# A change to a kernel

A Trainium2 kernel in raw Bass. Each change is traced through the code before it is run; then its result is given, and at the end why.

## The inputs

From the reference program:

~~~python
kernel_name = 'mk_recurrent_d1_jaxref_r8_d03f1b'
_drawn_inputs = setup_inputs
def setup_inputs(seed: int=0):
    np.random.seed(seed)
    _w = jnp.asarray
    def _L0_attn_setup():
        import jax, jax.numpy as jnp
        import numpy as np
        B, SQ, H = (2, 256, 256)
        NH = 16
        HN = H // NH
        key = jax.random.key(seed)
        ks = jax.random.split(key, 6)
        query = jax.random.normal(ks[0], (B, SQ, H), dtype=jnp.float32)
        k_in = jax.random.normal(ks[1], (B, SQ, H), dtype=jnp.float32)
        v_in = jax.random.normal(ks[2], (B, SQ, H), dtype=jnp.float32)
        Wqkv = jax.random.normal(ks[3], (3 * H, H), dtype=jnp.float32) * (1.0 / np.sqrt(H))
        Wproj = jax.random.normal(ks[4], (H, H), dtype=jnp.float32) * (1.0 / np.sqrt(H))
        bproj = jnp.zeros((H,), dtype=jnp.float32)
        return {'query': query, 'key': k_in, 'value': v_in, 'Wqkv': Wqkv, 'Wproj': Wproj, 'bproj': bproj}
    _L0_attn_in = _L0_attn_setup()
    def _L0_ffn_setup():
        import jax, jax.numpy as jnp
        import numpy as np
        L, N, E, H, K = (256, 8, 256, 1024, 8)
        key = jax.random.key(seed)
        ks = jax.random.split(key, 6)
        return {'x': jax.random.normal(ks[0], (L, N, E), dtype=jnp.float32), 'proj1': jax.random.normal(ks[1], (H, E), dtype=jnp.float32) * 0.02, 'proj1_bias': jax.random.normal(ks[2], (H,), dtype=jnp.float32) * 0.02, 'proj2': jax.random.normal(ks[3], (E, H), dtype=jnp.float32) * 0.02, 'proj2_bias': jax.random.normal(ks[4], (E,), dtype=jnp.float32) * 0.02, 'gate_w': jax.random.normal(ks[5], (E, K), dtype=jnp.float32)}
    _L0_ffn_in = _L0_ffn_setup()
    _d = {'L0_attn_query': _L0_attn_in['query'], 'L0_attn_key': _L0_attn_in['key'], 'L0_attn_value': _L0_attn_in['value'], 'L0_attn_Wqkv': _L0_attn_in['Wqkv'], 'L0_attn_Wproj': _L0_attn_in['Wproj'], 'L0_attn_bproj': _L0_attn_in['bproj'], 'L0_ffn_proj1': _L0_ffn_in['proj1'], 'L0_ffn_proj1_bias': _L0_ffn_in['proj1_bias'], 'L0_ffn_proj2': _L0_ffn_in['proj2'], 'L0_ffn_proj2_bias': _L0_ffn_in['proj2_bias'], 'L0_ffn_gate_w': _L0_ffn_in['gate_w']}
    _x0 = _d['L0_attn_query']
    _d['L0_attn_query'] = jax.random.normal(jax.random.fold_in(jax.random.key(seed), 1), (4, 256, 256), dtype=_x0.dtype)
    del _x0
    return _d
def setup_inputs(seed=0):
    import zlib
    import numpy as np
    out = dict(_drawn_inputs(seed))
    spreads = {'L0_attn_bproj': (0.0, 2.0)}
    factors = {'L0_attn_Wqkv': 6.253,
     'L0_attn_Wproj': 6.218,
     'L0_ffn_proj1': 5.661,
     'L0_ffn_proj1_bias': 8.0,
     'L0_ffn_proj2': 4.859,
     'L0_ffn_proj2_bias': 8.0}
    for name, (base, spread) in spreads.items():
        noise = np.random.default_rng([zlib.crc32(name.encode()), seed]).standard_normal(out[name].shape)
        drawn = base * np.exp(spread * noise) if base else spread * noise
        out[name] = jnp.asarray(drawn.astype(out[name].dtype))
    for name, factor in factors.items():
        out[name] = (out[name] * factor).astype(out[name].dtype)
    return out
~~~

## The kernel

This version passes the check below. Parts that the changes do not touch are left out, as marked.

~~~python
import concourse.bass as bass
from concourse import mybir
from contextlib import ExitStack
B, SQ, E = 4, 256, 256
NH, HN = 16, 16
F = 1024
P = 128
TOK = B * SQ
TT = TOK // P
HALF = TOK // 2
KC = E // P
FC = F // P
EPS = 1e-5
SCALE = HN ** -0.5
HP = NH // 2
GROUPS = B * 4
STK = 48
STM = STK + 2
WARM = 5
EARLY = TT // 2
ON_POOL = (2, 3, 4, 5, 6)
BY_ACT = (4, 6)
VW = HN + 1
TOGETHER = [(0, 1, 2), (3, 4, 5), (6, 7, 8), (9,), (10, 11)]
SPOTS = {("F2", 4): (6, 0), ("F2", 5): (7, 0), ("F2", 6): (6, 0), ("F2", 7): (7, 0),
         ("PV", 0): (6, 0), ("PV", 1): (6, 1), ("PV", 2): (7, 0), ("PV", 3): (7, 0), ("PV", 4): (7, 1), ("PV", 5): (6, 0),
         ("PV", 6): (6, 0), ("PV", 7): (6, 1), ("PV", 8): (7, 0), ("PV", 9): (7, 0), ("PV", 10): (6, 0), ("PV", 11): (6, 1),
         ("PV", 12): (6, 0), ("PV", 13): (2, 0), ("PV", 14): (3, 0), ("PV", 15): (7, 0),
         ("PJ", 0): (6, 0), ("PJ", 1): (6, 1), ("PJ", 2): (7, 0), ("PJ", 3): (7, 1), ("PJ", 4): (6, 0), ("PJ", 5): (5, 0),
         ("PJ", 6): (4, 0), ("PJ", 7): (0, 0)}
BESIDE = {("PV", 1): ("PV", 0), ("PV", 4): ("PV", 3), ("PV", 7): ("PV", 6), ("PV", 11): ("PV", 10),
          ("PJ", 1): ("PJ", 0), ("PJ", 3): ("PJ", 2)}
LAST = GROUPS - B
CHUNKS = (0, 2, 1, 3)
PAIRS = ([(j, b) for half in range(2) for j in range(2) for b in (2 * half, 2 * half + 1)]
         + [(j, b) for j in range(2, 4) for b in range(B)])
def build_order():
    order = [("XT", 0)] + 2 * [("KEEP", 7)]
    order += [("QA", i, a, b) for a, b in ((0, 0), (1, 0), (0, 1)) for i in (0, 1)]
    order += [("QA", i, a, b) for a, b in ((0, 0), (0, 1)) for i in (2, 3)]
    order += [("XT", 1)] + [("QA", i, 1, 0) for i in (2, 3)]
    order += [("QK", 0, i) for i in CHUNKS]
    order += [("XT", 2), ("V", 0, 0), ("XT", 3), ("V", 0, 1)] + [("QK", 1, i) for i in CHUNKS]
    ffn = [("F2", u, part) for u in range(TT) for part in range(4)]
    filler = [("F1", n) for n in range(FC)] + [("V", 1, p) for p in range(2)]
    filler += ffn[:4 * TT // 2] + [("F1", n) for n in range(FC, 2 * FC)]
    units = [("S", w) for w in range(2 * GROUPS)]
    for ahead in (4, 2, 3, 3, 4, 4, 4, 3, 2, 3, 2):
        order += [filler.pop(0) for _ in range(ahead)] + [units.pop(0) for _ in range(min(3, len(units)))]
    assert not filler and not units
    for j in range(HP // 2):
        order.insert(order.index(("S", 2 * PAIRS.index((j, B - 1)) + 1)) + 1, ("MT", j))
    def st(n):
        return [("ST", w) for w in range(3 * n, min(3 * n + 3, 2 * GROUPS))]
    def f2(u, *parts):
        return [("F2", u, part) for part in parts]
    def pv(*groups):
        return [("PV", g) for g in groups]
    def pj(*tiles):
        return [("PJ", u, kc) for u in tiles for kc in range(KC)]
    def fin(*tiles):
        return [("FIN", u) for u in tiles]
    order += f2(4, 0, 1) + st(0) + f2(4, 2, 3) + f2(5, 0) + st(1) + f2(5, 1, 2, 3) + st(2) + pv(0, 1, 2)
    order += st(3) + [("TURN", 0, 0)] + f2(6, 0, 1, 2, 3) + st(4) + pv(3, 4, 5)
    order += st(5) + [("TURN", 1, 0), ("TURN", 0, 1)] + f2(7, 0, 1, 2, 3) + st(6) + pv(6, 7, 8)
    order += st(7) + [("TURN", 1, 1), ("GATE",)] + pj(0, 1) + fin(0, 1) + pv(9) + st(8) + pv(10, 11)
    order += st(9) + [("TURN", 0, 2)] + pj(2, 3) + [("TURN", 1, 2)] + fin(2, 3) + st(10) + pv(12, 13, 14, 15) + pj(4) + fin(4)
    return order + pj(5) + [("PJ", 6, 0), ("PJ", 7, 0), ("FIN", 5), ("PJ", 6, 1), ("FIN", 6), ("PJ", 7, 1), ("FIN", 7)]
def layer_kernel(nc, x, wqkv, w1, b1, w2, b2, wp, bp, out):
    f32, f32r = mybir.dt.float32, mybir.dt.float32r
    ALU, ACT, AX = mybir.AluOpType, mybir.ActivationFunctionType, mybir.AxisListType
    order = build_order()
    def steps(*kinds):
        return [s for s in order if s[0] in kinds]
    ctx = ExitStack()
    with ctx:
        def sem(name):
            return ctx.enter_context(nc.semaphore(name))
        slab = 53184
        arena = ctx.enter_context(nc.sbuf_tensor("arena", [P, slab], f32))
        base = nc.sbuf_base - slab * 4
        used = [0]
        def at(name, shape, dtype, where=None):
            size = 4
            for n in shape[1:]:
                size *= n
            if where is None:
                where = used[0]
                used[0] += (size + 31) // 32 * 32
                assert used[0] <= slab * 4, (name, used[0])
            return nc.alloc_sbuf_tensor_at(name, shape, dtype, offset=base + where)
        KB = 1024
        hT_at = used[0]
        hTh = at("hTh", [P, FC, HALF], f32r)
        hTl_at = used[0]
        hTl = at("hTl", [P, FC, HALF], f32r)
# ... lines 97 to 100 left out
        PT = at("PT", [P, 4, 2, 2, SQ], f32, stage_at)
# ... lines 102 to 110 left out
        xTh = at("xTh", [P, KC, TOK], f32r)
        xTl_at = used[0]
        xTl = at("xTl", [P, KC, TOK], f32r)
        xb = at("xb", [P, TT, E], f32, xTh_at)
        fin = at("fin", [P, 4, E], f32, xTl_at)
# ... lines 116 to 118 left out
        w1h = at("w1h", [P, KC, F], f32r)
        PT_more = at("PT_more", [P, 2, 2, 2, SQ], f32, w1h_at)
        w1l_at = used[0]
        w1l = at("w1l", [P, KC, F], f32r)
# ... lines 123 to 125 left out
        w2s = at("w2s", [P, FC, 2, E], f32r)
# ... lines 127 to 129 left out
        wqh = at("wqh", [P, 3, KC, E], f32r)
        wql_at = used[0]
        wql = at("wql", [P, 3, KC, E], f32r)
        wqkv_raw = at("wqkv_raw", [P, 3, KC, E], f32, hTl_at)
        gate = at("gate", [P, TT, E], f32, wq_at)
        yh = at("yh", [P, 2, E], f32, wq_at + 8 * KB)
        th = at("th", [P, 2, E], f32, wq_at + 10 * KB)
        VA = at("VA", [P, TT, NH, VW], f32)
# ... lines 138 to 153 left out
        bank = ctx.enter_context(nc.psum_tensor("bank", [P, 8, HALF], f32))
# ... lines 155 to 161 left out
        wqk_hi, wqk_lo, wv_hi, wv_lo, w1_hi, w1_lo, w2_hi, w2_lo = (
            sem(n) for n in ("wqk_hi", "wqk_lo", "wv_hi", "wv_lo", "w1_hi", "w1_lo", "w2_hi", "w2_lo"))
# ... lines 164 to 167 left out
        v_made, v_out, f1_made, gelu_done = sem("v_made"), sem("v_out"), sem("f1_made"), sem("gelu_done")
        h_hi, h_lo, warm_set = sem("h_hi"), sem("h_lo"), sem("warm_set")
        stacked = [[sem(f"stacked{h}{q}") for q in range(2)] for h in range(2)]
        ones_rows = sem("ones_rows")
        s_made, max_done, st_made, exp_done = sem("s_made"), sem("max_done"), sem("st_made"), sem("exp_done")
        mt_done, m_hi, m_lo = sem("mt_done"), sem("m_hi"), sem("m_lo")
        m_rows = [sem(f"m_rows{j}") for j in range(HP // 2)]
# ... lines 175 to 177 left out
        f2_made, f2_out, b2_half, yh_side, yh_done, yh_part, yh_pool, th_done, gate_done, gate_part, gate_pool, bg_done, xb_done = (
            sem(n) for n in ("f2_made", "f2_out", "b2_half", "yh_side", "yh_done", "yh_part", "yh_pool", "th_done",
                              "gate_done", "gate_part",
                              "gate_pool", "bg_done", "xb_done"))
        pj_made, gated, fin_done, fin_pool = sem("pj_made"), sem("gated"), sem("fin_done"), sem("fin_pool")
        first_f1 = order.index(("F1", 0))
        def banks():
            home, free, taken, turn, count = {}, {}, {}, 0, {}
            for n, s in enumerate(order):
                kind = s[0]
                if kind in ("MT", "GATE", "TURN", "FIN", "KEEP"):
                    continue
                if kind == "QA":
                    home[s] = (4 + s[1],)
                    continue
                if kind == "F2" and s[1] < EARLY and s[2] > 0:
                    continue
                late = s[:2] in SPOTS
                if kind == "XT":
                    home[s] = (2 * (s[1] % 2), 2 * (s[1] % 2) + 1)
                elif kind == "S":
                    home[s] = (2 * (s[1] % 3), 2 * (s[1] % 3) + 1)
                elif kind == "ST":
                    home[s] = (2 * ((s[1] + 2) % 3), 2 * ((s[1] + 2) % 3) + 1)
                elif late:
                    home[s] = (SPOTS[s[:2]][0],)
                else:
                    home[s] = (4 + turn % 4,) if n < first_f1 else (6 + turn % 2,)
                    turn += 1
                beside = BESIDE.get(s[:2])
                free[s] = list(dict.fromkeys(w for k in home[s] for who, w in taken.get(k, ()) if who != beside))
                whole = not late or kind == "PV" or s[2] == (KC - 1 if kind == "PJ" else 3)
                if whole:
                    count[kind] = count.get(kind, 0) + 1
                done = {"XT": xt_lo, "QK": qk_lo, "V": v_out, "F1": gelu_done, "F2": yh_done if late else f2_out,
                        "S": max_done, "ST": exp_done, "PV": cd_out, "PJ": gated}[kind]
                for k in home[s]:
                    taken[k] = [e for e in taken.get(k, ()) if e[0] == beside]
                    if whole:
                        value = count[kind] * (KC if kind == "XT" else 1) - (EARLY if kind == "F2" and late else 0)
                        taken[k].append((s[:2], (done, value)))
            return home, free
        home, free = banks()
        def bank_of(*s):
            return bank[:, home[s][0], :]
        def spot(kind, n):
            k, half = SPOTS[kind, n]
            return bank[:, k, half * E:(half + 1) * E]
        def exp_of(w):
            place = w % 8
            return PT[:, place] if place < 4 else PT_more[:, place - 4] if place < 6 else PT_last[:, place - 6]
        def sums_of(u):
            return gate[:, EARLY + 2 * (u % 2):EARLY + 2 * (u % 2) + 2]
        def scores_of(*s):
            return bank[:, home[s][0]:home[s][0] + 2, :].rearrange("p a (q c) -> p a q c", q=2)
        def ctx_of(j):
            return ctxT_last if j == HP // 2 - 1 else ctxT
        def quarter(w, c, q):
            return w[:, c].rearrange("p k (q g r) -> p k q g r", q=2, r=4)[:, :, q]
        def as_loaded(c, q):
            return wqkv_raw[:, c].rearrange("p k (g q r) -> p k g q r", q=2, r=4)[:, :, :, q]
        out_t = out.rearrange("(b p t) e -> p b t e", p=P, t=2)
        def store(engine, queue, u):
            if u in ON_POOL:
                engine.wait_ge(fin_pool, ON_POOL.index(u) + 1)
            else:
                engine.wait_ge(fin_done, u + 1 - len([n for n in ON_POOL if n < u]))
            queue.dma_start(out_t[:, u // 2, u % 2, :], fin[:, u % 4, :]).then_inc(stored[u], 16)
        def halves_of(g):
            kc, odd = divmod(g % B, 2)
            return ctxn[:, kc, :].rearrange("p (c r) -> p c r", r=32)[:, :, HN * odd:HN * (odd + 1)]
        def by_rows(n):
            return cd[:, n, :].rearrange("p (c r) -> p c r", r=32)
# ... lines 251 to 304 left out
        def _(pool):
# ... lines 306 to 312 left out
            def rsqrt(b):
                pool.wait_ge(veps_done, b + 1)
                nc.gpsimd.tensor_tensor(rstd[:, 2 * b:2 * b + 2], veps[:, 2 * b:2 * b + 2],
                                        mhalf[:, 2 * b:2 * b + 2], ALU.pow).then_inc(rstd_done, 1)
# ... lines 317 to 348 left out
            def split_maxima(j):
                pool.wait_ge(mt_done, j + 1)
                nc.gpsimd.tensor_copy(mm[:, j, 0, :], mt[:, j, :]).then_inc(m_hi, 1)
                pool.wait_ge(m_hi, j + 1)
                nc.gpsimd.tensor_tensor(mm[:, j, 1, :], mt[:, j, :], mm[:, j, 0, :].bitcast(f32),
                                        ALU.subtract).then_inc(m_lo, 1)
# ... lines 355 to 376 left out
            def add_bias(u):
                if u < EARLY:
                    pool.wait_ge(gate_pool, u + 1)
                else:
                    pool.wait_ge(gate_done, u - EARLY + 1)
                if u >= 2:
                    pool.wait_ge(xb_done, u - 1)
                nc.gpsimd.tensor_tensor(bg[:, u % 2, :], gate[:, u, :], bps[:], ALU.mult).then_inc(bg_done, 1)
                pool.wait_ge(bg_done, u + 1)
                nc.gpsimd.tensor_tensor(xb[:, u, :], xb[:, u, :], bg[:, u % 2, :], ALU.add).then_inc(xb_done, 1)
            n_gate = 0
            for s in order[order.index(("ST", 0)):]:
# ... lines 389 to 402 left out
                if s[0] == "FIN" and s[1] in ON_POOL:
                    u = s[1]
                    pool.wait_ge(gated, u + 1)
                    pool.wait_ge(xb_done, u + 1)
                    nc.gpsimd.tensor_tensor(fin[:, u % 4, :], fin[:, u % 4, :], xb[:, u, :], ALU.add).then_inc(fin_pool, 1)
                last = 4 if s == ("ST", 0) else s[1] if s[0] == "F2" and s[2] == 3 else TT if s[0] == "GATE" else 0
                while n_gate < last:
                    add_bias(n_gate)
                    n_gate += 1
        @block.scalar
        def _(act):
            act.wait_ge(warm_set, 1)
            nc.scalar.activation(rc[0:1, 0, 0:1], warm[0:1, 0:1], ACT.Gelu)
            def high_wqk(c):
                act.wait_ge(wqkv_in[c], 16)
                for q in range(2):
                    nc.scalar.activation(quarter(wqh, c, q), as_loaded(c, q), ACT.Copy).then_inc(wqk_hi, 1)
            high_wqk(0)
            n_qk = n_v = n_f1 = late = 0
            for s in order:
                if s[0] == "XT":
                    b = s[1]
                    act.wait_ge(xt_made, b + 1)
                    for kc in range(KC):
                        nc.scalar.activation(xTh[:, kc, b * SQ:(b + 1) * SQ], bank[:, home[("XT", b)][kc], 0:SQ],
# ... lines 428 to 432 left out
                elif s[0] == "QK":
# ... lines 434 to 438 left out
                    if n_qk in (2, 4):
                        act.wait_ge(w1_in, 16)
                        kc = n_qk // 2 - 1
                        nc.scalar.activation(w1h[:, kc, :], w1_raw[:, kc, :], ACT.Copy).then_inc(w1_hi, 1)
                elif s[0] == "V":
                    h, p = s[1:]
                    act.wait_ge(v_made, n_v + 1)
                    tt = 4 * h + 2 * p
                    nc.scalar.activation(VA[:, tt:tt + 2, :, 0:HN],
                                         bank_of(*s).rearrange("p (t n d) -> p t n d", t=2, d=HN),
                                         ACT.Copy).then_inc(v_out, 1)
                    n_v += 1
                elif s[0] == "F1":
# ... lines 452 to 461 left out
                    if n_f1 == FC + 6:
                        act.wait_ge(wp_in, 128)
                        act.wait_ge(stacked[1][0], 192)
                        act.wait_ge(stacked[1][1], 192)
                        nc.scalar.activation(wph[:], wps[:], ACT.Copy).then_inc(wp_hi, 1)
                    act.wait_ge(f1_made, n_f1 + 1)
                    nc.scalar.activation(hG[:, f, :], bank_of(*s), ACT.Gelu,
                                         bias=b1s[:, f:f + 1]).then_inc(gelu_done, 1)
                    n_f1 += 1
                    act.wait_ge(gelu_done, n_f1)
                    nc.scalar.activation(hTh[:, f, :], hG[:, f, :], ACT.Copy).then_inc(h_hi, 1)
                elif s[0] == "ST":
# ... lines 474 to 480 left out
                    if w >= 8:
                        act.wait_ge(pv_made, (w - 8) // 2 + 1)
                    nc.scalar.activation(exp_of(w), scores_of(*s), ACT.Exp).then_inc(exp_done, 1)
                    if late and w % 3 == 2:
                        act.wait_ge(yh_done, late - EARLY + 1)
                        if late >= EARLY + 2:
                            act.wait_ge(gate_done, late - EARLY - 1)
                        else:
                            act.wait_ge(gate_pool, late - 1)
                        nc.scalar.activation(th[:, late % 2, :], yh[:, late % 2, :], ACT.Tanh).then_inc(th_done, 1)
                        late = 0
                elif s[0] == "F2" and s[2] == 3 and s[1] < EARLY:
                    u = s[1]
                    if u == 0:
                        act.wait_ge(v_made, 4)
                    act.wait_ge(f2_made, u + 1)
                    if u >= 2:
                        act.wait_ge(gate_pool, u - 1)
                    nc.scalar.activation(sums_of(u).rearrange("p a e -> p (a e)"), bank_of("F2", u, 0), ACT.Copy,
                                         scale=0.5).then_inc(f2_out, 1)
                    act.wait_ge(yh_pool, u + 1)
                    nc.scalar.activation(th[:, u % 2, :], sums_of(u)[:, 0], ACT.Tanh).then_inc(th_done, 1)
                elif s[0] == "F2" and s[2] == 3:
                    late = s[1]
            for u in BY_ACT:
                store(act, act, u)
        @block.vector
        def _(dve):
            def norm_stats(b):
                dve.wait_ge(x_in[b], 16)
                for t in (2 * b, 2 * b + 1):
                    nc.vector.bn_stats(stats[:, t, :], xs[:, t, :]).then_inc(stats_done, 1)
            def norm_eps(b):
                for t in (2 * b, 2 * b + 1):
                    dve.wait_ge(stats_done, t + 1)
                    nc.vector.bn_aggr(mv[:, t, :], stats[:, t, :]).then_inc(mv_done, 1)
                dve.wait_ge(mv_done, 2 * b + 2)
                nc.vector.tensor_scalar_add(veps[:, 2 * b:2 * b + 2], mv[:, 2 * b:2 * b + 2, 1],
                                            EPS).then_inc(veps_done, 1)
            def norm_apply(b):
                dve.wait_ge(rstd_done, b + 1)
                for t in (2 * b, 2 * b + 1):
                    nc.vector.tensor_scalar(xs[:, t, :], xs[:, t, :], mv[:, t, 0:1], rstd[:, t:t + 1],
                                            ALU.subtract, ALU.mult).then_inc(xn_done, 1)
            def turn_back(g):
                j, kc = g // B, g % B // 2
                if g < LAST:
                    dve.wait_ge(norm_done, g + 1)
                else:
                    dve.wait_ge(norm_pool, g - LAST + 1)
                if 1 <= j < HP // 2 - 1:
                    dve.wait_ge(ct_lo, KC * (j - 1) + kc + 1)
                nc.vector.transpose(ctx_of(j)[:, kc, :], ctxn[:, kc, :]).then_inc(turned, 1)
            def finish_gate(u):
                dve.wait_ge(gate_pool, EARLY)
                dve.wait_ge(yh_done, u - EARLY + 1)
                dve.wait_ge(th_done, u + 1)
                nc.vector.scalar_tensor_tensor(gate[:, u, :], th[:, u % 2, :], 1.0, yh[:, u % 2, :],
                                               ALU.add, ALU.mult).then_inc(gate_done, 1)
# ... lines 540 to 550 left out
            for s in order:
# ... lines 552 to 556 left out
                        nc.vector.tensor_tensor(xTl[:, kc, cols], bank[:, home[("XT", b)][kc], 0:SQ],
                                                xTh[:, kc, cols].bitcast(f32), ALU.subtract).then_inc(xt_lo, 1)
# ... lines 559 to 620 left out
                                                ALU.mult).then_inc(norm_done, 1)
                        if odd:
                            turn_back(g)
                elif s[0] == "F2" and s[2] == 3 and s[1] >= EARLY:
                    u = s[1]
                    if u == EARLY:
                        dve.wait_ge(b2_half, 1)
                    dve.wait_ge(f2_made, u + 1)
                    if u >= EARLY + 2:
                        dve.wait_ge(gate_done, u - EARLY - 1)
                    else:
                        dve.wait_ge(gate_pool, u - 1)
                    nc.vector.scalar_tensor_tensor(yh[:, u % 2, :], bank_of("F2", u, 0)[:, E:2 * E], 0.5, b2s[:],
                                                   ALU.mult, ALU.add).then_inc(yh_side, 1)
                    dve.wait_ge(yh_side, u - EARLY + 1)
                    nc.vector.scalar_tensor_tensor(yh[:, u % 2, :], bank_of("F2", u, 0)[:, 0:E], 0.5, yh[:, u % 2, :],
                                                   ALU.mult, ALU.add).then_inc(yh_done, 1)
                    if u > EARLY:
                        finish_gate(u - 1)
                elif s[0] == "GATE":
                    finish_gate(TT - 1)
                elif s[0] == "TURN":
                    kc, j = s[1:]
                    dve.wait_ge(ct_hi, KC * j + kc + 1)
# ... lines 645 to 655 left out
                    nc.vector.tensor_tensor(fin[:, u % 4, :] if u < TT - 1 else spot("PJ", u), spot("PJ", u),
                                            gate[:, u, :], ALU.mult).then_inc(gated, 1)
# ... lines 658 to 665 left out
                    nc.vector.tensor_tensor(fin[:, u % 4, :], fin[:, u % 4, :] if u < TT - 1 else spot("PJ", u),
                                            xb[:, u, :], ALU.add).then_inc(fin_done, 1)
        @block.tensor
        def _(pe):
            def product(dst, lhs, rhs, chunks, first=True, last=True, rhs_hi=None, lhs_lo=None, rhs_lo=None,
                        passes=((0, 0), (1, 0), (0, 1))):
                todo = [(kc, a, b) for a, b in passes for kc in chunks]
                for n, (kc, a, b) in enumerate(todo):
                    if rhs_hi and (a, b) == (0, 0):
                        pe.wait_ge(rhs_hi[0], rhs_hi[1] + kc + 1)
                    if rhs_lo and (a, b) == (0, 1):
                        pe.wait_ge(rhs_lo[0], rhs_lo[1] + kc + 1)
                    if lhs_lo and (a, b, kc) == (1, 0, chunks[0]):
                        pe.wait_ge(*lhs_lo)
                    m = nc.tensor.matmul(dst, lhs(kc, a), rhs(kc, b), start=first and n == 0,
                                         stop=last and n == len(todo) - 1)
                return m
            def wait_free(s):
                for done, value in free[s]:
                    pe.wait_ge(done, value)
            def warm_up():
                for _ in range(WARM):
                    nc.tensor.matmul(bank[:, 7, 0:HALF // 2], warm[:, 0:P], warm[:], start=True, stop=True)
            def project(s, at, width, **passes):
                i = s[2]
                cols = slice(at, at + width)
                seen = KC * (cols.stop // SQ - 1)
                return product(bank_of(*s)[:, at % HALF:at % HALF + width],
                               lambda kc, a: (wqh, wql)[a][:, i // 2, kc, (i % 2) * P:(i % 2 + 1) * P],
                               lambda kc, a: (xTh, xTl)[a][:, kc, cols], range(KC),
                               rhs_hi=(xt_hi, seen), lhs_lo=(wqk_lo, i + 1), rhs_lo=(xt_lo, seen), **passes)
            pe.wait_ge(warm_set, 1)
            warm_up()
            pe.wait_ge(ident_ready, 1)
            for s in order:
                if s[0] == "XT":
                    b = s[1]
                    wait_free(s)
# ... lines 704 to 706 left out
                            last = nc.tensor.transpose(bank[:, home[("XT", b)][kc], 0:SQ][:, t * P:(t + 1) * P],
                                                       xs[:, 2 * b + t, kc * P:(kc + 1) * P], ident[:])
# ... lines 709 to 715 left out
                elif s[0] == "QK":
                    h, i = s[1:]
                    pe.wait_ge(wqk_hi, i + 1)
                    wait_free(s)
                    last = project(s, h * HALF + (SQ if h == 0 else 0), SQ if h == 0 else HALF)
                    last.then_inc(qk_made, 1)
                elif s[0] == "V":
                    h, p = s[1:]
                    pe.wait_ge(wv_lo, 1)
                    wait_free(s)
                    for t in range(2):
                        c = (4 * h + 2 * p + t) * P
                        last = product(bank_of(*s)[:, t * E:(t + 1) * E],
                                       lambda kc, a: (xTh, xTl)[a][:, kc, c:c + P],
                                       lambda kc, a: (wqh, wql)[a][:, 2, kc, :], range(KC))
                    last.then_inc(v_made, 1)
                elif s[0] == "F1":
                    h, f = divmod(s[1], FC)
                    pe.wait_ge(w1_hi, 2)
                    wait_free(s)
                    product(bank_of(*s),
                            lambda kc, a: (w1h, w1l)[a][:, kc, f * P:(f + 1) * P],
                            lambda kc, a: (xTh, xTl)[a][:, kc, h * HALF:(h + 1) * HALF], range(KC),
                            lhs_lo=(w1_lo, 2)).then_inc(f1_made, 1)
                elif s[0] == "S":
                    j, b = PAIRS[s[1] // 2]
                    hp = 2 * j + s[1] % 2
# ... lines 743 to 752 left out
                elif s[0] == "ST":
# ... lines 754 to 759 left out
                    for kt in range(2):
                        for par in range(2):
                            rows = slice(64 * par, 64 * par + STM)
                            c = b * SQ + kt * P
                            last = nc.tensor.matmul(scores_of(*s)[:, par, kt, :], ks[rows, hp, c:c + P],
                                                    qs[rows, hp, b * SQ:(b + 1) * SQ], start=True, stop=True)
                    last.then_inc(st_made, 1)
                elif s[0] == "F2":
                    u, part = s[1:]
                    fs = range(2 * part, 2 * part + 2)
                    c = (u % 4) * P
                    pe.wait_ge(h_lo, FC * (u // 4) + fs[-1] + 1)
                    if part == 0:
                        pe.wait_ge(w2_lo, 2)
                    if part == 0 or u >= EARLY:
                        wait_free(s)
                    for fc in fs:
                        for low in ((False, True) if fc < FC - 1 else (True, False)):
                            if low:
                                m = nc.tensor.matmul(bank_of("F2", u, 0)[:, 0:E], hTl[:, fc, c:c + P], w2s[:, fc, 0, :],
                                                     start=False, stop=False)
                            else:
                                m = nc.tensor.matmul(bank_of("F2", u, 0), hTh[:, fc, c:c + P],
                                                     w2s[:, fc].rearrange("p a e -> p (a e)"),
                                                     start=fc == 0, stop=fc == FC - 1)
                    if part == 3:
                        m.then_inc(f2_made, 1)
                elif s[0] == "PV":
                    g = s[1]
                    j, b = divmod(g, B)
# ... lines 790 to 798 left out
                            last = nc.tensor.matmul(spot("PV", g)[32 * m:32 * m + VW, :], VA[:, 2 * b + kt, 4 * j + m, :],
                                                    exp_of(w)[:, m % 2, kt, :], start=(kt == 0), stop=(kt == 1))
# ... lines 801 to 809 left out
                        last = nc.tensor.matmul(spot("PJ", u), ctx_of(j)[:, kc, qt * P:(qt + 1) * P],
                                                wps[:, kc, :], start=kc == 0, stop=kc == KC - 1)
# ... lines 812 to 820 left out
def kernel(**inputs):
# ... lines 822 to 829 left out
    def chunks(wt):
        return np.ascontiguousarray(wt.reshape(-1, P, wt.shape[1]).transpose(1, 0, 2))
# ... lines 832 to 843 left out
    args = [nc.dram_tensor(n, v.shape, f32, kind="ExternalInput").ap() for n, v in arrays.items()]
    out = nc.dram_tensor("out", (TOK, E), f32, kind="ExternalOutput").ap()
# ... lines 846 to 849 left out
~~~

## The check

Each version is built for the chip and then run in the instruction-level simulator with its race detector on. The run must end, and the outputs must be finite and agree with the reference within bounds. A version can fail by a data race, a semaphore race, a deadlock, NaN or inf, wrong values, a read of memory that it has not written, or a refusal by the build. The simulator fills memory that was never written with NaN and refuses most reads of bytes that still belong to an earlier tile.

## Change 1, to the kernel above

~~~diff
--- before.py
+++ after.py
@@ -21,6 +21,11 @@
 ON_POOL = (2, 3, 4, 5, 6)
 BY_ACT = (4, 6)
 VW = HN + 1
+PARTS = {"R1": 2, "RV": 2, "R2": 4}
+S_PLAN = [("R1", 0, ()), ("R1", 1, (1, 2, 3)), ("R1", 2, (1, 3)), ("R1", 3, (1, 2, 3)), ("RV", 0, (0, 1, 3)),
+          ("R2", 0, (0, 2, 3, 5, 6)), ("R2", 1, (0, 1, 3, 4, 5, 7)), ("R1", 4, (1, 2, 3)), ("R1", 5, (1, 3)),
+          ("R1", 6, (1, 2, 3)), ("R1", 7, (1, 3))]
+LATE_ST = [((1, 0), (2, 1), (3, 2), (5, 3), (6, 4), (7, 5)), ((3, 12), (3, 13), (3, 14))]
 TOGETHER = [(0, 1, 2), (3, 4, 5), (6, 7, 8), (9,), (10, 11)]
 SPOTS = {("F2", 4): (6, 0), ("F2", 5): (7, 0), ("F2", 6): (6, 0), ("F2", 7): (7, 0),
          ("PV", 0): (6, 0), ("PV", 1): (6, 1), ("PV", 2): (7, 0), ("PV", 3): (7, 0), ("PV", 4): (7, 1), ("PV", 5): (6, 0),
@@ -34,6 +39,12 @@
 CHUNKS = (0, 2, 1, 3)
 PAIRS = ([(j, b) for half in range(2) for j in range(2) for b in (2 * half, 2 * half + 1)]
          + [(j, b) for j in range(2, 4) for b in range(B)])
+def members(kind, p, *part):
+    if kind == "RV":
+        return [("V", 1, 0), ("V", 1, 1)]
+    return [({"R1": "F1", "R2": "F2"}[kind], n) + (part if kind == "R2" else ()) for n in (2 * p, 2 * p + 1)]
+def pieces(kind, p):
+    return [(kind, p, turn, part) for turn in range(2) for part in range(PARTS[kind])]
 def build_order():
     order = [("XT", 0)] + 2 * [("KEEP", 7)]
     order += [("QA", i, a, b) for a, b in ((0, 0), (1, 0), (0, 1)) for i in (0, 1)]
@@ -41,29 +52,33 @@
     order += [("XT", 1)] + [("QA", i, 1, 0) for i in (2, 3)]
     order += [("QK", 0, i) for i in CHUNKS]
     order += [("XT", 2), ("V", 0, 0), ("XT", 3), ("V", 0, 1)] + [("QK", 1, i) for i in CHUNKS]
-    ffn = [("F2", u, part) for u in range(TT) for part in range(4)]
-    filler = [("F1", n) for n in range(FC)] + [("V", 1, p) for p in range(2)]
-    filler += ffn[:4 * TT // 2] + [("F1", n) for n in range(FC, 2 * FC)]
     units = [("S", w) for w in range(2 * GROUPS)]
-    for ahead in (4, 2, 3, 3, 4, 4, 4, 3, 2, 3, 2):
-        order += [filler.pop(0) for _ in range(ahead)] + [units.pop(0) for _ in range(min(3, len(units)))]
-    assert not filler and not units
+    for kind, p, behind in S_PLAN:
+        for n, piece in enumerate(pieces(kind, p)):
+            order.append(piece)
+            if n in behind:
+                order.append(units.pop(0))
+        order += members(kind, p, 3)
+    assert not units
     for j in range(HP // 2):
         order.insert(order.index(("S", 2 * PAIRS.index((j, B - 1)) + 1)) + 1, ("MT", j))
     def st(n):
         return [("ST", w) for w in range(3 * n, min(3 * n + 3, 2 * GROUPS))]
-    def f2(u, *parts):
-        return [("F2", u, part) for part in parts]
+    def f2(p, *behind):
+        steps = []
+        for n, piece in enumerate(pieces("R2", p)):
+            steps += [piece] + [("ST", w) for at, w in behind if at == n]
+        return steps + members("R2", p, 3)
     def pv(*groups):
         return [("PV", g) for g in groups]
     def pj(*tiles):
         return [("PJ", u, kc) for u in tiles for kc in range(KC)]
     def fin(*tiles):
         return [("FIN", u) for u in tiles]
-    order += f2(4, 0, 1) + st(0) + f2(4, 2, 3) + f2(5, 0) + st(1) + f2(5, 1, 2, 3) + st(2) + pv(0, 1, 2)
-    order += st(3) + [("TURN", 0, 0)] + f2(6, 0, 1, 2, 3) + st(4) + pv(3, 4, 5)
-    order += st(5) + [("TURN", 1, 0), ("TURN", 0, 1)] + f2(7, 0, 1, 2, 3) + st(6) + pv(6, 7, 8)
-    order += st(7) + [("TURN", 1, 1), ("GATE",)] + pj(0, 1) + fin(0, 1) + pv(9) + st(8) + pv(10, 11)
+    order += f2(2, *LATE_ST[0]) + st(2) + [("TANH", 4), ("TANH", 5), ("GATE", 4), ("GATE", 5)] + pv(0, 1, 2)
+    order += st(3) + [("TURN", 0, 0)] + f2(3, *LATE_ST[1]) + st(5) + [("TANH", 6), ("TANH", 7)] + pv(3, 4, 5)
+    order += [("TURN", 1, 0), ("TURN", 0, 1), ("GATE", 6), ("GATE", 7)] + st(6) + pv(6, 7, 8)
+    order += st(7) + [("TURN", 1, 1)] + pj(0, 1) + fin(0, 1) + pv(9) + st(8) + pv(10, 11)
     order += st(9) + [("TURN", 0, 2)] + pj(2, 3) + [("TURN", 1, 2)] + fin(2, 3) + st(10) + pv(12, 13, 14, 15) + pj(4) + fin(4)
     return order + pj(5) + [("PJ", 6, 0), ("PJ", 7, 0), ("FIN", 5), ("PJ", 6, 1), ("FIN", 6), ("PJ", 7, 1), ("FIN", 7)]
 def layer_kernel(nc, x, wqkv, w1, b1, w2, b2, wp, bp, out):
@@ -168,7 +183,7 @@
         v_made, v_out, f1_made, gelu_done = sem("v_made"), sem("v_out"), sem("f1_made"), sem("gelu_done")
         h_hi, h_lo, warm_set = sem("h_hi"), sem("h_lo"), sem("warm_set")
         stacked = [[sem(f"stacked{h}{q}") for q in range(2)] for h in range(2)]
-        ones_rows = sem("ones_rows")
+        ones_rows, turn_made = sem("ones_rows"), sem("turn_made")
         s_made, max_done, st_made, exp_done = sem("s_made"), sem("max_done"), sem("st_made"), sem("exp_done")
         mt_done, m_hi, m_lo = sem("mt_done"), sem("m_hi"), sem("m_lo")
         m_rows = [sem(f"m_rows{j}") for j in range(HP // 2)]
@@ -180,33 +195,27 @@
                               "gate_done", "gate_part",
                               "gate_pool", "bg_done", "xb_done"))
         pj_made, gated, fin_done, fin_pool = sem("pj_made"), sem("gated"), sem("fin_done"), sem("fin_pool")
-        first_f1 = order.index(("F1", 0))
+        first_f1 = order.index(("R1", 0, 0, 0))
         def banks():
             home, free, taken, turn, count = {}, {}, {}, 0, {}
-            for n, s in enumerate(order):
+            def place(n, s):
+                nonlocal turn
                 kind = s[0]
-                if kind in ("MT", "GATE", "TURN", "FIN", "KEEP"):
-                    continue
-                if kind == "QA":
-                    home[s] = (4 + s[1],)
-                    continue
-                if kind == "F2" and s[1] < EARLY and s[2] > 0:
-                    continue
                 late = s[:2] in SPOTS
                 if kind == "XT":
                     home[s] = (2 * (s[1] % 2), 2 * (s[1] % 2) + 1)
                 elif kind == "S":
-                    home[s] = (2 * (s[1] % 3), 2 * (s[1] % 3) + 1)
+                    home[s] = (2 * (s[1] % 2), 2 * (s[1] % 2) + 1)
                 elif kind == "ST":
                     home[s] = (2 * ((s[1] + 2) % 3), 2 * ((s[1] + 2) % 3) + 1)
                 elif late:
                     home[s] = (SPOTS[s[:2]][0],)
                 else:
-                    home[s] = (4 + turn % 4,) if n < first_f1 else (6 + turn % 2,)
+                    home[s] = (4 + turn % 4,)
                     turn += 1
                 beside = BESIDE.get(s[:2])
                 free[s] = list(dict.fromkeys(w for k in home[s] for who, w in taken.get(k, ()) if who != beside))
-                whole = not late or kind == "PV" or s[2] == (KC - 1 if kind == "PJ" else 3)
+                whole = kind != "PJ" or s[2] == KC - 1
                 if whole:
                     count[kind] = count.get(kind, 0) + 1
                 done = {"XT": xt_lo, "QK": qk_lo, "V": v_out, "F1": gelu_done, "F2": yh_done if late else f2_out,
@@ -216,6 +225,15 @@
                     if whole:
                         value = count[kind] * (KC if kind == "XT" else 1) - (EARLY if kind == "F2" and late else 0)
                         taken[k].append((s[:2], (done, value)))
+            for n, s in enumerate(order):
+                if s[0] == "QA":
+                    home[s] = (4 + s[1],)
+                elif s[0] in PARTS:
+                    if s[2:] == (0, 0):
+                        for one in members(*s[:2], 0):
+                            place(n, one)
+                elif s[0] in ("XT", "QK", "S", "ST", "PV", "PJ") or s[:2] == ("V", 0):
+                    place(n, s)
             return home, free
         home, free = banks()
         def bank_of(*s):
@@ -405,7 +423,7 @@
                     pool.wait_ge(gated, u + 1)
                     pool.wait_ge(xb_done, u + 1)
                     nc.gpsimd.tensor_tensor(fin[:, u % 4, :], fin[:, u % 4, :], xb[:, u, :], ALU.add).then_inc(fin_pool, 1)
-                last = 4 if s == ("ST", 0) else s[1] if s[0] == "F2" and s[2] == 3 else TT if s[0] == "GATE" else 0
+                last = 4 if s == ("ST", 0) else s[1] + 1 if s[0] == "GATE" else 0
                 while n_gate < last:
                     add_bias(n_gate)
                     n_gate += 1
@@ -418,7 +436,7 @@
                 for q in range(2):
                     nc.scalar.activation(quarter(wqh, c, q), as_loaded(c, q), ACT.Copy).then_inc(wqk_hi, 1)
             high_wqk(0)
-            n_qk = n_v = n_f1 = late = 0
+            n_qk = n_v = n_f1 = 0
             for s in order:
                 if s[0] == "XT":
                     b = s[1]
@@ -442,7 +460,7 @@
                         nc.scalar.activation(w1h[:, kc, :], w1_raw[:, kc, :], ACT.Copy).then_inc(w1_hi, 1)
                 elif s[0] == "V":
                     h, p = s[1:]
-                    act.wait_ge(v_made, n_v + 1)
+                    act.wait_ge(v_made, n_v + 1 if h == 0 else 4)
                     tt = 4 * h + 2 * p
                     nc.scalar.activation(VA[:, tt:tt + 2, :, 0:HN],
                                          bank_of(*s).rearrange("p (t n d) -> p t n d", t=2, d=HN),
@@ -464,7 +482,7 @@
                         act.wait_ge(stacked[1][0], 192)
                         act.wait_ge(stacked[1][1], 192)
                         nc.scalar.activation(wph[:], wps[:], ACT.Copy).then_inc(wp_hi, 1)
-                    act.wait_ge(f1_made, n_f1 + 1)
+                    act.wait_ge(f1_made, 2 * (n_f1 // 2) + 2)
                     nc.scalar.activation(hG[:, f, :], bank_of(*s), ACT.Gelu,
                                          bias=b1s[:, f:f + 1]).then_inc(gelu_done, 1)
                     n_f1 += 1
@@ -481,27 +499,25 @@
                     if w >= 8:
                         act.wait_ge(pv_made, (w - 8) // 2 + 1)
                     nc.scalar.activation(exp_of(w), scores_of(*s), ACT.Exp).then_inc(exp_done, 1)
-                    if late and w % 3 == 2:
-                        act.wait_ge(yh_done, late - EARLY + 1)
-                        if late >= EARLY + 2:
-                            act.wait_ge(gate_done, late - EARLY - 1)
-                        else:
-                            act.wait_ge(gate_pool, late - 1)
-                        nc.scalar.activation(th[:, late % 2, :], yh[:, late % 2, :], ACT.Tanh).then_inc(th_done, 1)
-                        late = 0
-                elif s[0] == "F2" and s[2] == 3 and s[1] < EARLY:
+                elif s[0] == "TANH":
+                    u = s[1]
+                    act.wait_ge(yh_done, u - EARLY + 1)
+                    if u >= EARLY + 2:
+                        act.wait_ge(gate_done, u - EARLY - 1)
+                    else:
+                        act.wait_ge(gate_pool, u - 1)
+                    nc.scalar.activation(th[:, u % 2, :], yh[:, u % 2, :], ACT.Tanh).then_inc(th_done, 1)
+                elif s[0] == "F2" and s[1] < EARLY:
                     u = s[1]
                     if u == 0:
                         act.wait_ge(v_made, 4)
-                    act.wait_ge(f2_made, u + 1)
+                    act.wait_ge(f2_made, 2 * (u // 2) + 2)
                     if u >= 2:
                         act.wait_ge(gate_pool, u - 1)
                     nc.scalar.activation(sums_of(u).rearrange("p a e -> p (a e)"), bank_of("F2", u, 0), ACT.Copy,
                                          scale=0.5).then_inc(f2_out, 1)
                     act.wait_ge(yh_pool, u + 1)
                     nc.scalar.activation(th[:, u % 2, :], sums_of(u)[:, 0], ACT.Tanh).then_inc(th_done, 1)
-                elif s[0] == "F2" and s[2] == 3:
-                    late = s[1]
             for u in BY_ACT:
                 store(act, act, u)
         @block.vector
@@ -621,11 +637,11 @@
                                                 ALU.mult).then_inc(norm_done, 1)
                         if odd:
                             turn_back(g)
-                elif s[0] == "F2" and s[2] == 3 and s[1] >= EARLY:
+                elif s[0] == "F2" and s[1] >= EARLY:
                     u = s[1]
                     if u == EARLY:
                         dve.wait_ge(b2_half, 1)
-                    dve.wait_ge(f2_made, u + 1)
+                    dve.wait_ge(f2_made, 2 * (u // 2) + 2)
                     if u >= EARLY + 2:
                         dve.wait_ge(gate_done, u - EARLY - 1)
                     else:
@@ -635,10 +651,8 @@
                     dve.wait_ge(yh_side, u - EARLY + 1)
                     nc.vector.scalar_tensor_tensor(yh[:, u % 2, :], bank_of("F2", u, 0)[:, 0:E], 0.5, yh[:, u % 2, :],
                                                    ALU.mult, ALU.add).then_inc(yh_done, 1)
-                    if u > EARLY:
-                        finish_gate(u - 1)
                 elif s[0] == "GATE":
-                    finish_gate(TT - 1)
+                    finish_gate(s[1])
                 elif s[0] == "TURN":
                     kc, j = s[1:]
                     dve.wait_ge(ct_hi, KC * j + kc + 1)
@@ -697,6 +711,7 @@
             pe.wait_ge(warm_set, 1)
             warm_up()
             pe.wait_ge(ident_ready, 1)
+            n_turn = 0
             for s in order:
                 if s[0] == "XT":
                     b = s[1]
@@ -719,24 +734,69 @@
                     wait_free(s)
                     last = project(s, h * HALF + (SQ if h == 0 else 0), SQ if h == 0 else HALF)
                     last.then_inc(qk_made, 1)
-                elif s[0] == "V":
-                    h, p = s[1:]
+                elif s[:2] == ("V", 0):
                     pe.wait_ge(wv_lo, 1)
                     wait_free(s)
                     for t in range(2):
-                        c = (4 * h + 2 * p + t) * P
+                        c = (2 * s[2] + t) * P
                         last = product(bank_of(*s)[:, t * E:(t + 1) * E],
                                        lambda kc, a: (xTh, xTl)[a][:, kc, c:c + P],
                                        lambda kc, a: (wqh, wql)[a][:, 2, kc, :], range(KC))
                     last.then_inc(v_made, 1)
-                elif s[0] == "F1":
-                    h, f = divmod(s[1], FC)
-                    pe.wait_ge(w1_hi, 2)
-                    wait_free(s)
-                    product(bank_of(*s),
-                            lambda kc, a: (w1h, w1l)[a][:, kc, f * P:(f + 1) * P],
-                            lambda kc, a: (xTh, xTl)[a][:, kc, h * HALF:(h + 1) * HALF], range(KC),
-                            lhs_lo=(w1_lo, 2)).then_inc(f1_made, 1)
+                elif s[0] in PARTS:
+                    kind, p, turn, part = s
+                    both = members(kind, p, 0)
+                    if (turn, part) == (0, 0):
+                        for one in both:
+                            wait_free(one)
+                    if (turn, part) == (1, 0):
+                        n_turn += 2
+                        pe.wait_ge(turn_made, n_turn)
+                    first, end = (turn, part) == (0, 0), part == PARTS[kind] - 1
+                    if kind == "R1":
+                        pe.wait_ge(w1_hi, 2)
+                        todo = [(kc, a, b) for a, b in ((0, 0), (1, 0), (0, 1)) for kc in range(KC)]
+                        todo = todo[3 * part:3 * part + 3]
+                        if part == 0:
+                            pe.wait_ge(w1_lo, 1)
+                        if part == 1:
+                            pe.wait_ge(w1_lo, 2)
+                        made = f1_made
+                    elif kind == "RV":
+                        todo = [(kc, a, b) for a, b in ((0, 0), (1, 0), (0, 1)) for kc in range(KC)]
+                        made = v_made
+                    else:
+                        pe.wait_ge(h_lo, FC * (p // 2) + 2 * part + 2)
+                        pe.wait_ge(w2_lo, 2)
+                        todo = [(fc, low) for fc in (2 * part, 2 * part + 1)
+                                for low in ((0, 1) if fc < FC - 1 else (1, 0))]
+                        made = f2_made
+                    for n, item in enumerate(todo):
+                        for half in range(2):
+                            one = both[turn ^ half]
+                            rows = slice(64 * half, 64 * half + 64)
+                            if kind == "R1":
+                                kc, a, b = item
+                                h, f = divmod(one[1], FC)
+                                dst = bank_of(*one)
+                                lhs = (w1h, w1l)[a][rows, kc, f * P:(f + 1) * P]
+                                rhs = (xTh, xTl)[b][rows, kc, h * HALF:(h + 1) * HALF]
+                            elif kind == "RV":
+                                kc, a, b = item
+                                c = (4 + 2 * one[2] + part) * P
+                                dst = bank_of(*one)[:, part * E:(part + 1) * E]
+                                lhs = (xTh, xTl)[a][rows, kc, c:c + P]
+                                rhs = (wqh, wql)[b][rows, 2, kc, :]
+                            else:
+                                fc, low = item
+                                c = (one[1] % 4) * P
+                                dst = bank_of(*one)[:, 0:E] if low else bank_of(*one)
+                                lhs = (hTh, hTl)[low][rows, fc, c:c + P]
+                                rhs = w2s[rows, fc, 0, :] if low else w2s[rows, fc].rearrange("p a e -> p (a e)")
+                            done = end and n == len(todo) - 1
+                            m = nc.tensor.matmul(dst, lhs, rhs, start=first and n == 0, stop=done and turn == 1)
+                            if done:
+                                m.then_inc(made if turn == 1 else turn_made, 1)
                 elif s[0] == "S":
                     j, b = PAIRS[s[1] // 2]
                     hp = 2 * j + s[1] % 2
@@ -764,26 +824,6 @@
                             last = nc.tensor.matmul(scores_of(*s)[:, par, kt, :], ks[rows, hp, c:c + P],
                                                     qs[rows, hp, b * SQ:(b + 1) * SQ], start=True, stop=True)
                     last.then_inc(st_made, 1)
-                elif s[0] == "F2":
-                    u, part = s[1:]
-                    fs = range(2 * part, 2 * part + 2)
-                    c = (u % 4) * P
-                    pe.wait_ge(h_lo, FC * (u // 4) + fs[-1] + 1)
-                    if part == 0:
-                        pe.wait_ge(w2_lo, 2)
-                    if part == 0 or u >= EARLY:
-                        wait_free(s)
-                    for fc in fs:
-                        for low in ((False, True) if fc < FC - 1 else (True, False)):
-                            if low:
-                                m = nc.tensor.matmul(bank_of("F2", u, 0)[:, 0:E], hTl[:, fc, c:c + P], w2s[:, fc, 0, :],
-                                                     start=False, stop=False)
-                            else:
-                                m = nc.tensor.matmul(bank_of("F2", u, 0), hTh[:, fc, c:c + P],
-                                                     w2s[:, fc].rearrange("p a e -> p (a e)"),
-                                                     start=fc == 0, stop=fc == FC - 1)
-                    if part == 3:
-                        m.then_inc(f2_made, 1)
                 elif s[0] == "PV":
                     g = s[1]
                     j, b = divmod(g, B)
~~~

### Trace

1. The diff in order.
 - Constants: `PARTS`, `S_PLAN`, `LATE_ST`.
 - `members`/`pieces`: pair markers and half-array pieces.
 - `build_order`: F1, V 1 and F2 become pairs R1, RV, R2; ST, TANH and GATE steps move; `st(5)` moves ahead of `pv(3, 4, 5)`.
 - New semaphore `turn_made`.
 - `banks`: `place` helper, S on banks 0-3, other work on 4-7.
 - Pool: `last` follows `GATE u`.
 - ACT: V, F1 and F2 wait for even counts; TANH is its own step.
 - DVE: even `f2_made`, `finish_gate(s[1])`.
 - PE: pairs split by rows 0-63 and 64-127; the old F1 and F2 blocks go.

2. Does the plan use every S and ST once? The `behind` lengths are 0, 3, 2, 3, 3, 5, 6, 3, 2, 3, 2, which sum to 32 = `2 * GROUPS`. R1 and RV have 4 pieces (index to 3) and R2 has 8 (index to 7), so all indices exist. ST: 0-5 in `f2(2)`, 6-8, 9-11, 12-14 in `f2(3)`, 15-17 in `st(5)`, then 18-31. Each appears once.

3. Bank homes. Ten QK/V 0 units take turns 0-9, so F1 0 and 1 get banks 6, 7; R1 1 gets 4, 5; R1 3 4, 5; RV 6, 7; R2 0 4, 5; R2 1 6, 7; R1 7 6, 7. R1 4 waits `f2_out` 1 and 2. R2 2 on banks 6, 7 waits `gelu_done` 15 and 16. ST 0 on banks 4, 5 waits 13 and 14. ST 1 and ST 2 wait `max_done` 31 and 32. The key `("F2", n, 0)` matches `bank_of("F2", u, 0)`. These agree.

4. Can two row tiles write one bank together? In turn 0, half 0 goes to `both[0]` and half 1 to `both[1]`; turn 1 swaps them. The Trainium skill says that different row tiles must not write one bank at the same time. The last matmul of each half raises `turn_made`, giving 2 per pair, and `n_turn += 2; pe.wait_ge(turn_made, n_turn)` stands before turn 1. Matmuls complete in program order, so the swap is guarded. S and ST pieces in between use banks 0-5: S has 0-3 while pairs have 4-7, and ST has 0-5 while R2 2 and R2 3 have 6, 7.

5. Accumulation bits. `start=first and n == 0` fires once per bank. For RV, part 1 writes columns 256-511 without a start; the bank's bits were cleared by part 0, so its first write overwrites and later ones add. For R2, the first item is fc 0 with low 0, the full 512 columns. The last item at fc 7 is also full width, because the order is `(1, 0)`. The operands match the old products: `w2s[rows, fc, 0, :]` into 0:E for the low part, both halves otherwise. Values hold.

6. Waits removed and kept. R1 part 0 uses only kc 0 of `w1l` and waits `w1_lo` 1; part 1 waits 2. `xTl` was covered by the QK waits on `xt_lo` 8, and V weights by `wv_lo` at V 0. R2 waits `h_lo` 2, 4, 6, 8 (plus 8 for p >= 2). `hTh` is rewritten by F1 8 only after `f1_made` 10, which follows R2 1 on PE. `v_made` reaches 4 after RV. The producer of `w1_lo` is left out; a single in-order producer would suffice.

7. Late order, first stretch. PE: R2 2 with ST 0-5, ST 6, 7, 8, PV 0, 1, 2. ACT at ST 8 waits `pv_made` (8-8)//2+1 = 1. PE issues ST 8 on banks 2, 3 after ST 5's exp (`exp_done` 6), then PV 0, which needs bank 6 free (`yh_done` 1). DVE supplies that from `f2_made` 6 and `gate_pool` 3, without TANH 4. So `pv_made` 1 arrives, ACT finishes ST 8 and TANH 4 and 5, and DVE does GATE 4 and 5. Pool's `add_bias(4)` gets `gate_done` 1. This stretch advances.

8. Second stretch. Order: ST 9, 10, 11, TURN 0 0, R2 3 with ST 12, 13, 14 after piece 3, then `st(5)` = ST 15, 16, 17, TANH 6, TANH 7, and only then `pv(3, 4, 5)`. ACT waits `act.wait_ge(pv_made, (w - 8) // 2 + 1)`: w=9 needs 1, w=10 and 11 need 2, w=12 and 13 need 3, w=14 needs 4. R2 3 waits for PV 0-2 to be copied out, through `cd_out` 1, 2, 3; DVE can reach those after GATE 5.

9. Where does `pv_made` 4 come from? `exp_of(14)` is place 6, the slot of w=6, so the wait protects PV 3's operand. The increment line is left out, but this formula counts one per PV (two w per group). Before PV 3, PE has issued PV 0, 1, 2 only, so `pv_made` stands at 3. ACT therefore blocks at ST 14 until PE runs PV 3.

10. Does PE reach PV 3? ST homes are `2 * ((s[1] + 2) % 3)`:
 - ST 15: 17 % 3 = 2, banks 4, 5, last held by ST 12, free at `exp_done` 13. ACT gives that, with `pv_made` 3.
 - ST 16: 18 % 3 = 0, banks 0, 1, held by ST 13, `exp_done` 14. Given.
 - ST 17: 19 % 3 = 1, banks 2, 3, held by ST 14 (16 % 3 = 1), `exp_done` 15.
 `free[("ST", 17)]` holds `(exp_done, 15)`, because `count["ST"]` is 15 at ST 14. The fifteenth `exp_done` is ACT's exp of ST 14, which waits for `pv_made` 4.
 So PE at ST 17 waits for ACT's ST 14, and ACT's ST 14 waits for PV 3, behind ST 17 in PE's queue. Only LDWEIGHTS can be pulled ahead on that queue; matmuls keep their order.

11. Might another step break the cycle? The PE lines in the ST branch that hold `wait_free(s)` are among those left out, but the list is computed for every ST. Without it, ST 17 would overwrite scores ACT has not read. In the old order, `st(4)` was followed by `pv(3, 4, 5)` and then `st(5)`, so PE ran PV 3 with ST 14 still unread and the cycle did not exist. The new order moves three ST ahead of that PV. ACT runs in order, so no later exp can be done first.

12. Remaining places. GATE 6 and 7 need TANH 6 and 7, which sit behind ST 14 on ACT. They stall as a result and are not a separate cause. Later `st(6)` to `st(10)` keep their old place relative to PV. early_gate is left out and does not enter this cycle.

13. Weighing. Row pairing, bits and banks hold on the printed lines. The cycle ST 17 (PE) → exp 14 (ACT) → PV 3 (PE) follows from fixed program orders on two in-order queues, so it should occur on every schedule. The forecast is a deadlock, the remaining doubt being the unprinted wait and increment lines.

Verdict before the run: it deadlocks (chance of passing: 4 in 100).

### Result

The version deadlocked.

~~~text
DeadlockException: Deadlock detected!
simulate(): machine quiescent with 24 timeline(s) still parked — deadlock:
  core 0 I-2246: parked on SemWait { wait: SyncWait { sync_type: semaphore, id: 160, ant_name: Some("exp_done"), wait_mode: sem_ge_imm, wait_value: Some(15), wait_reg: None }, receive_overhead_ns: 29 }
  core 0 I-233: parked on SemWait { wait: SyncWait { sync_type: semaphore, id: 193, ant_name: Some("fin_done"), wait_mode: sem_ge_imm, wait_value: Some(1), wait_reg: None }, receive_overhead_ns: 0 }
  core 0 I-409: parked on SemWait { wait: SyncWait { sync_type: semaphore, id: 173, ant_name: Some("turned"), wait_mode: sem_ge_imm, wait_value: Some(2), wait_reg: None }, receive_overhead_ns: 35 }
  core 0 I-657: parked on SemWait { wait: SyncWait { sync_type: semaphore, id: 168, ant_name: Some("pv_made"), wait_mode: sem_ge_imm, wait_value: Some(4), wait_reg: None }, receive_overhead_ns: 8 }
[cut]
~~~

## Trying a fix

Step 10 found this cycle: `exp_done` 15 is ST 17's wait on PE, and `pv_made` 4 is ACT's wait at ST 14. The parked `turned` 2 and `fin_done` 1 likely follow; the message is cut. PV 3 must precede `st(5)` on PE.

~~~diff
--- before.py
+++ after.py
@@ -77,5 +77,5 @@
         return [("FIN", u) for u in tiles]
     order += f2(2, *LATE_ST[0]) + st(2) + [("TANH", 4), ("TANH", 5), ("GATE", 4), ("GATE", 5)] + pv(0, 1, 2)
-    order += st(3) + [("TURN", 0, 0)] + f2(3, *LATE_ST[1]) + st(5) + [("TANH", 6), ("TANH", 7)] + pv(3, 4, 5)
+    order += st(3) + [("TURN", 0, 0)] + f2(3, *LATE_ST[1]) + pv(3, 4, 5) + st(5) + [("TANH", 6), ("TANH", 7)]
     order += [("TURN", 1, 0), ("TURN", 0, 1), ("GATE", 6), ("GATE", 7)] + st(6) + pv(6, 7, 8)
     order += st(7) + [("TURN", 1, 1)] + pj(0, 1) + fin(0, 1) + pv(9) + st(8) + pv(10, 11)
~~~

PV 3 to 5 need `yh_done` 3 and 4, which DVE reaches with `gate_done` 1 and 2, and exps through ST 11. They raise `pv_made` to 6, so ACT finishes ST 14 to 17, then TANH 6 and 7. `st(6)` to `st(10)` ask for no PV behind a blocked ST. Counts and banks keep their values. The risk is a fault in the tail, which the first run never reached, or in unprinted waits. Chance of passing: 85 in 100.

The patched version passed the check.

The version patched in one line passed, so the run bears out the order of PV 3 and ST 17 (not run on a chip). It cures the fault and keeps the row pairing. It gives up `st(5)` ahead of `pv(3, 4, 5)`, more than the fault required: by the printed waits only PV 3 had to precede ST 17, but no run tested `pv(3)` alone in front. The `turned` and `fin_done` readings remain guesses at left-out lines.

## Why change 1 failed

The deciding rule is in the code's waits, together with the Trainium skill: ScalarE's queue is strict FIFO and matmuls keep program order. A bank that an ST holds is freed by its exp, and an exp's slot is freed by the PV that reads its old contents; that PV has to stand on PE before any score step that waits for that exp or, since ACT runs in order, for a later one. The earlier order of `st(4)`, `pv(3, 4, 5)`, `st(5)` gave this. A chip would hang too (not run).

The trace in hindsight. Steps 8 to 10 decided it and hold. Step 1 was too wide in two places that do not bear on the cycle: V 0 still waits for `n_v + 1`, which is 1 and then 2, and the units that take turns go to banks 4-7, while ST keeps banks 0-5. Step 9 took the unprinted increment as one per PV, and step 10 took `wait_free(s)` in the left-out ST lines; the parked waits fit both. Step 6's order for `w1_lo` and step 8's view that DVE reaches `cd_out` 3 also rested on unseen lines. PE had passed R2 3 when it stopped, which fits the latter. The patched version leaves the `w1_lo` waits and step 4's turn guard as they were, so its pass fits both.

To carry over. When score steps are moved ahead of the products that free their exp slots, compute for each one both the bank-free value and the consumer's slot wait, and check that the product the slot wait needs is issued before the first PE wait that depends on that exp.
